# A change to a kernel

A Trainium2 kernel in Tile for eight cores. Each change is traced through the code before it is run; then its result is given, and at the end why.

## The inputs

From the reference program:

~~~python
kernel_name = 'mk_hybrid_d1_jaxref_r8_871ede'
~~~

The reference program's inputs, by name, type and shape, before any split over the cores:

~~~text
L0_attn_a_x: bfloat16 [16, 512, 128]
L0_attn_a_W: bfloat16 [384, 128]
L0_attn_a_b: bfloat16 [384]
L0_attn_b_Wqkv: bfloat16 [384, 128]
L0_attn_b_bqkv: bfloat16 [384]
L0_attn_b_Wout: bfloat16 [128, 128]
L0_attn_b_bout: bfloat16 [128]
L0_attn_b_proj: bfloat16 [16, 8, 64]
L0_ffn_router: bfloat16 [128, 8]
L0_ffn_experts_gate: bfloat16 [8, 128, 64]
L0_ffn_experts_up: bfloat16 [8, 128, 64]
L0_ffn_experts_down: bfloat16 [8, 64, 128]
L0_ffn_shared_gate: bfloat16 [128, 128]
L0_ffn_shared_up: bfloat16 [128, 128]
L0_ffn_shared_down: bfloat16 [128, 128]
~~~

## The kernel

This version passes the check below.

~~~python
from concourse import bass, mybir
F32 = mybir.dt.float32
BF16 = mybir.dt.bfloat16
AF = mybir.ActivationFunctionType
ALU = mybir.AluOpType
AX = mybir.AxisListType
EPS = 1e-5
DELTA = 1e-6
def input_shard_spec():
    return {"L0_attn_a_x": (("core_a", "core_b", "hbm"), None, None)}
class Net:
    def __init__(self, tc, ins, pools):
        self.tc, self.nc, self.ins = tc, tc.nc, {k: v[:] for k, v in ins.items()}
        self.const, self.work, self.small, self.big, self.sm = pools
    def setup(self):
        nc, ins, const = self.nc, self.ins, self.const
        self.xb = const.tile([128, 8, 128], BF16, name="xb")
        xr = ins["L0_attn_a_x"].flatten_outer_dims().rearrange("(n p) c -> p n c", p=128)
        for b in range(2):
            nc.sync.dma_start(out=self.xb[:, 4 * b : 4 * b + 4, :], in_=xr[:, 4 * b : 4 * b + 4, :])
        wa = const.tile([128, 3, 128], BF16, name="wa")
        nc.scalar.dma_start(out=wa[:], in_=ins["L0_attn_a_W"].rearrange("(n p) c -> p n c", p=128))
        ba = const.tile([128, 3], BF16, name="ba")
        nc.scalar.dma_start(out=ba[:], in_=ins["L0_attn_a_b"].rearrange("(n p) -> p n", p=128))
        wb = const.tile([128, 3, 128], BF16, name="wb")
        nc.scalar.dma_start(out=wb[:], in_=ins["L0_attn_b_Wqkv"].rearrange("(n p) c -> p n c", p=128))
        bb = const.tile([128, 3], BF16, name="bb")
        nc.scalar.dma_start(out=bb[:], in_=ins["L0_attn_b_bqkv"].rearrange("(n p) -> p n", p=128))
        self.router = const.tile([128, 8], BF16, name="router")
        nc.sync.dma_start(out=self.router[:], in_=ins["L0_ffn_router"])
        self.wg = const.tile([128, 8, 64], BF16, name="wg")
        nc.sync.dma_start(out=self.wg[:], in_=ins["L0_ffn_experts_gate"].rearrange("e h d -> h e d"))
        self.wu = const.tile([128, 8, 64], BF16, name="wu")
        nc.sync.dma_start(out=self.wu[:], in_=ins["L0_ffn_experts_up"].rearrange("e h d -> h e d"))
        wd0 = const.tile([128, 4, 128], BF16, name="wd0")
        nc.sync.dma_start(
            out=wd0[:], in_=ins["L0_ffn_experts_down"].flatten_outer_dims().rearrange("(n p) c -> p n c", p=128)
        )
        self.sg = const.tile([128, 128], BF16, name="sg")
        nc.sync.dma_start(out=self.sg[:], in_=ins["L0_ffn_shared_gate"])
        self.su = const.tile([128, 128], BF16, name="su")
        nc.sync.dma_start(out=self.su[:], in_=ins["L0_ffn_shared_up"])
        sd0 = const.tile([128, 128], BF16, name="sd0")
        nc.sync.dma_start(out=sd0[:], in_=ins["L0_ffn_shared_down"])
        wo = const.tile([128, 128], BF16, name="wo")
        nc.sync.dma_start(out=wo[:], in_=ins["L0_attn_b_Wout"])
        self.bout = const.tile([1, 128], BF16, name="bout")
        nc.sync.dma_start(out=self.bout[:], in_=ins["L0_attn_b_bout"].unsqueeze(0))
        pj = const.tile([128, 64], BF16, name="pj")
        nc.sync.dma_start(out=pj[:], in_=ins["L0_attn_b_proj"].flatten_outer_dims())
        self.ident = const.tile([128, 128], BF16, name="ident")
        nc.gpsimd.memset(self.ident[:], 0.0)
        nc.gpsimd.affine_select(
            out=self.ident[:], in_=self.ident[:], pattern=[[1, 128]], compare_op=ALU.not_equal,
            fill=1.0, base=0, channel_multiplier=-1,
        )
        self.mhalf = const.tile([128, 4], F32, name="mhalf")
        nc.gpsimd.memset(self.mhalf[:], -0.5)
        mask16 = const.tile([128, 16], F32, name="mask16")
        nc.gpsimd.memset(mask16[:], 1.0)
        nc.gpsimd.affine_select(
            out=mask16[:], in_=mask16[:], pattern=[[-8, 16]], compare_op=ALU.is_ge, fill=0.0, base=0, channel_multiplier=1
        )
        nc.gpsimd.affine_select(
            out=mask16[:], in_=mask16[:], pattern=[[8, 16]], compare_op=ALU.is_ge, fill=0.0, base=7, channel_multiplier=-1
        )
        self.maskm = const.tile([128, 4], F32, name="maskm")
        nc.vector.tensor_reduce(
            out=self.maskm[:], in_=mask16[:].rearrange("p (j m) -> p m j", m=4), axis=AX.X, op=ALU.add
        )
        self.tri = const.tile([128, 128], BF16, name="tri")
        nc.gpsimd.memset(self.tri[:], 1.0)
        nc.gpsimd.affine_select(
            out=self.tri[:], in_=self.tri[:], pattern=[[1, 128]], compare_op=ALU.is_ge, fill=0.0, base=0, channel_multiplier=-1
        )
        self.ones1 = const.tile([1, 128], BF16, name="ones1")
        nc.gpsimd.memset(self.ones1[:], 1.0)
        self.bd = const.tile([128, 2, 9], F32, name="bd")
        nc.gpsimd.memset(self.bd[:], 0.0)
        nc.gpsimd.memset(self.bd[0:64, 0, :], 1.0)
        nc.gpsimd.memset(self.bd[64:128, 1, :], 1.0)
        def aug(w, b, name):
            wm = const.tile([128, 3, 128], BF16, name=name)
            for n in range(3):
                nc.vector.tensor_scalar(
                    out=wm[:, n, 0:127], in0=w[:, n, 0:127], scalar1=w[:, n, 127:128], scalar2=None, op0=ALU.subtract
                )
            nc.vector.tensor_copy(out=wm[:, :, 127], in_=b[:])
            return wm
        wam = aug(wa, ba, "wam")
        wbm = aug(wb, bb, "wbm")
        pt = self.sm.tile([128, 512], BF16, name="pt", tag="sm")
        for n in range(3):
            nc.tensor.transpose(out=pt[:, n * 128 : (n + 1) * 128], in_=wam[:, n, :], identity=self.ident[:])
        nc.tensor.transpose(out=pt[:, 384:512], in_=wbm[:, 2, :], identity=self.ident[:])
        self.wT = const.tile([128, 4, 128], BF16, name="wT")
        nc.vector.tensor_copy(out=self.wT[:], in_=pt[:].rearrange("p (n c) -> p n c", n=4))
        self.wdn = const.tile([128, 4, 128], BF16, name="wdn")
        nc.gpsimd.tensor_scalar(out=self.wdn[:], in0=wd0[:], scalar1=0.5, scalar2=None, op0=ALU.mult)
        self.sdn = const.tile([128, 128], BF16, name="sdn")
        nc.gpsimd.tensor_scalar(out=self.sdn[:], in0=sd0[:], scalar1=0.5, scalar2=None, op0=ALU.mult)
        pt2 = self.sm.tile([128, 128], BF16, name="pt2", tag="sm")
        nc.tensor.transpose(out=pt2[:], in_=wo[:], identity=self.ident[:])
        self.woT = const.tile([128, 128], BF16, name="woT")
        nc.vector.tensor_copy(out=self.woT[:], in_=pt2[:])
        pbd = const.tile([128, 16, 64], BF16, name="pbd")
        nc.vector.tensor_tensor(
            out=pbd[:], in0=pj[:].unsqueeze(1).to_broadcast([128, 16, 64]),
            in1=mask16[:].unsqueeze(2).to_broadcast([128, 16, 64]), op=ALU.mult,
        )
        self.wqk = const.tile([128, 2, 1024], BF16, name="wqk")
        for n in range(2):
            pw = self.big.tile([128, 1024], F32, name="pw", tag="big")
            for hf in range(2):
                nc.tensor.matmul(
                    pw[:, hf * 512 : hf * 512 + 512], lhsT=wbm[:, n, :],
                    rhs=pbd[:, 8 * hf : 8 * hf + 8, :], start=True, stop=True,
                )
            nc.scalar.copy(out=self.wqk[:, n, :], in_=pw[:])
        self.cT, self.ci = [const.tile([128, 256], BF16, name=f"cT{n}") for n in range(3)], 0
        for t in self.cT:
            nc.gpsimd.memset(t[:], 0.0)
        self.sel = const.tile([128, 4, 128], BF16, name="sel")
        nc.gpsimd.memset(self.sel[:], 1.0)
        for base, cm, st in ((0, -64, 1), (63, 64, -1)):
            nc.gpsimd.affine_select(
                out=self.sel[:], in_=self.sel[:], pattern=[[128 * st, 4], [st, 128]], compare_op=ALU.is_ge, fill=0.0,
                base=base, channel_multiplier=cm,
            )
        self.x1 = const.tile([128, 8, 128], F32, name="x1")
        self.x2 = const.tile([128, 8, 128], F32, name="x2")
        self.x3 = const.tile([128, 8, 128], F32, name="x3")
        self.y = const.tile([128, 8, 128], BF16, name="y")
        self.va = [const.tile([128, 4, 16, 9], BF16, name=f"va{b}") for b in range(2)]
        for t in self.va:
            nc.gpsimd.memset(t[:, :, :, 8:9], 1.0)
        self.vb = [const.tile([128, 4, 16, 9], BF16, name=f"vb{b}") for b in range(2)]
        for t in self.vb:
            nc.gpsimd.memset(t[:, :, :, 8:9], 1.0)
        self.kT, self.qe, self.state = [None] * 2, [None] * 2, [None] * 2
    def ln(self, x, nb, augmented, tag):
        nc = self.nc
        st = self.small.tile([128, nb, 6], F32, name="st", tag="st" + tag)
        mv = self.small.tile([128, nb, 2], F32, name="mv", tag="mv" + tag)
        for b in range(nb):
            nc.vector.bn_stats(out=st[:, b, :], in_=x[:, b, :])
        for b in range(nb):
            nc.vector.bn_aggr(out=mv[:, b, :], in_=st[:, b, :])
        ve = self.small.tile([128, nb], F32, name="ve", tag="ve" + tag)
        nc.gpsimd.tensor_scalar(out=ve[:], in0=mv[:, :, 1], scalar1=EPS, scalar2=None, op0=ALU.add)
        rs = self.small.tile([128, nb], F32, name="rs", tag="rs" + tag)
        nc.gpsimd.tensor_tensor(out=rs[:], in0=ve[:], in1=self.mhalf[:, 0:nb], op=ALU.pow)
        nm = self.small.tile([128, nb], F32, name="nm", tag="nm" + tag)
        nc.vector.scalar_tensor_tensor(
            out=nm[:], in0=mv[:, :, 0], scalar=-1.0, in1=rs[:], op0=ALU.mult, op1=ALU.mult
        )
        xn = self.work.tile([128, nb, 128], BF16, name="xn", tag="xn" + tag)
        w = 127 if augmented else 128
        for b in range(nb):
            nc.gpsimd.tensor_scalar(
                out=xn[:, b, 0:w], in0=x[:, b, 0:w], scalar1=rs[:, b : b + 1], scalar2=nm[:, b : b + 1],
                op0=ALU.mult, op1=ALU.add,
            )
        if augmented:
            nc.gpsimd.memset(xn[:, :, 127:128], 1.0)
        pt = self.sm.tile([128, nb * 128], BF16, name="ptx", tag="sm")
        for b in range(nb):
            nc.tensor.transpose(out=pt[:, b * 128 : (b + 1) * 128], in_=xn[:, b, :], identity=self.ident[:])
        xt = self.work.tile([128, nb * 128], BF16, name="xt", tag="xt" + tag)
        nc.vector.tensor_copy(out=xt[:], in_=pt[:])
        return xt
    def qkv_a(self, b):
        nc = self.nc
        xt = self.ln(self.xb[:, 4 * b : 4 * b + 4, :], 4, True, "a")
        pq = self.sm.tile([128, 512], F32, name="pq", tag="sm")
        nc.tensor.matmul(pq[:], lhsT=self.wT[:, 0, :], rhs=xt[:], start=True, stop=True)
        qe = self.work.tile([128, 4, 512], BF16, name="qe", tag="qe")
        for m in range(4):
            if m % 2:
                nc.scalar.activation(out=qe[:, m, :], in_=pq[:], func=AF.Copy, scale=self.maskm[:, m : m + 1])
            else:
                nc.vector.tensor_scalar(
                    out=qe[:, m, :], in0=pq[:], scalar1=self.maskm[:, m : m + 1], scalar2=None, op0=ALU.mult
                )
        pk = self.sm.tile([128, 512], F32, name="pk", tag="sm")
        nc.tensor.matmul(pk[:], lhsT=self.wT[:, 1, :], rhs=xt[:], start=True, stop=True)
        kT = self.work.tile([128, 512], BF16, name="kT", tag="kT")
        nc.scalar.copy(out=kT[:], in_=pk[:])
        pv = self.sm.tile([128, 4, 16, 8], F32, name="pv", tag="sm")
        for j in range(4):
            nc.tensor.matmul(pv[:, j], lhsT=xt[:, j * 128 : j * 128 + 128], rhs=self.wT[:, 2, :], start=True, stop=True)
        nc.vector.tensor_copy(out=self.va[b][:, :, :, 0:8], in_=pv[:])
        self.qe[b], self.kT[b] = qe, kT
    def attn_a(self, b, i):
        nc = self.nc
        qe, kT, va = self.qe[b], self.kT[b], self.va[b]
        o = self.sm.tile([128, 16, 9], F32, name="o", tag="sm")
        for half in range(2):
            ps = []
            for j in range(i + 1):
                s = self.big.tile([128, 1024], F32, name="s", tag="big")
                for r in range(2):
                    p0 = 32 * (2 * half + r)
                    nc.tensor.matmul(
                        s[:, r * 512 : r * 512 + 512], lhsT=kT[p0 : p0 + 32, j * 128 : j * 128 + 128],
                        rhs=qe[p0 : p0 + 32, :, i * 128 : i * 128 + 128], start=True, stop=True,
                    )
                p = self.work.tile([128, 8, 128], BF16, name="p", tag="p", bufs=10)
                nc.scalar.activation(
                    out=p[:].rearrange("p h t -> p (h t)"), in_=s[:], func=AF.Exp, scale=8.0**-0.5
                )
                if j == i:
                    nc.gpsimd.affine_select(
                        out=p[:], in_=p[:], pattern=[[0, 8], [1, 128]], compare_op=ALU.is_ge, fill=0.0,
                        base=0, channel_multiplier=-1,
                    )
                ps.append(p)
            for hh in range(8):
                h = 8 * half + hh
                for j in range(i + 1):
                    nc.tensor.matmul(
                        o[:, h, :], lhsT=ps[j][:, hh, :], rhs=va[:, j, h, :], start=(j == 0), stop=(j == i)
                    )
        rec = self.small.tile([128, 16], F32, name="rec", tag="rec")
        nc.vector.reciprocal(out=rec[:], in_=o[:, :, 8])
        yt = self.work.tile([128, 16, 8], F32, name="yt", tag="yt")
        nc.vector.tensor_tensor(
            out=yt[:], in0=o[:, :, 0:8], in1=rec[:].unsqueeze(2).to_broadcast([128, 16, 8]), op=ALU.mult
        )
        n = 4 * b + i
        nc.gpsimd.tensor_tensor(
            out=self.x1[:, n, :], in0=yt[:].rearrange("p h d -> p (h d)"), in1=self.xb[:, n, :], op=ALU.add
        )
    def ffn(self, xi, xo, u):
        nc = self.nc
        xin = xi[:, 2 * u : 2 * u + 2, :]
        xt = self.ln(xin, 2, False, "f")
        lg = self.sm.tile([128, 2, 8], F32, name="lg", tag="sm")
        for b in range(2):
            nc.tensor.matmul(lg[:, b, :], lhsT=xt[:, b * 128 : b * 128 + 128], rhs=self.router[:], start=True, stop=True)
        mx = self.small.tile([128, 2, 8], F32, name="mx", tag="mx")
        for b in range(2):
            nc.vector.max(out=mx[:, b, :], in_=lg[:, b, :])
        d = self.small.tile([128, 2, 8], F32, name="d", tag="d")
        nc.vector.tensor_tensor(out=d[:], in0=lg[:], in1=mx[:, :, 0:1].to_broadcast([128, 2, 8]), op=ALU.subtract)
        mk = self.small.tile([128, 2, 8], F32, name="mk", tag="mk")
        nc.vector.tensor_tensor(out=mk[:], in0=lg[:], in1=mx[:, :, 1:2].to_broadcast([128, 2, 8]), op=ALU.is_ge)
        e = self.small.tile([128, 2, 8], F32, name="e", tag="e")
        nc.scalar.activation(out=e[:], in_=d[:], func=AF.Exp)
        sm = self.small.tile([128, 2], F32, name="sme", tag="sme")
        nc.vector.tensor_reduce(out=sm[:], in_=e[:], axis=AX.X, op=ALU.add)
        rs = self.small.tile([128, 2], F32, name="rse", tag="rse")
        nc.vector.reciprocal(out=rs[:], in_=sm[:])
        em = self.small.tile([128, 2, 8], F32, name="em", tag="em")
        nc.vector.tensor_tensor(out=em[:], in0=e[:], in1=mk[:], op=ALU.mult)
        cf = self.small.tile([128, 2, 8], BF16, name="cf", tag="cf")
        nc.vector.tensor_tensor(
            out=cf[:], in0=em[:], in1=rs[:].unsqueeze(2).to_broadcast([128, 2, 8]), op=ALU.mult
        )
        g = self.big.tile([128, 4, 256], F32, name="g", tag="big")
        for c in range(4):
            nc.tensor.matmul(g[:, c, :], lhsT=self.wg[:, 2 * c : 2 * c + 2, :], rhs=xt[:], start=True, stop=True)
        th = self.work.tile([128, 4, 256], BF16, name="th", tag="th")
        nc.scalar.activation(out=th[:], in_=g[:], func=AF.Tanh, scale=0.5)
        a = self.work.tile([128, 4, 256], BF16, name="a", tag="a")
        nc.vector.scalar_tensor_tensor(out=a[:], in0=th[:], scalar=1.0, in1=g[:], op0=ALU.add, op1=ALU.mult)
        up = self.big.tile([128, 4, 256], F32, name="up", tag="big")
        for c in range(4):
            nc.tensor.matmul(up[:, c, :], lhsT=self.wu[:, 2 * c : 2 * c + 2, :], rhs=xt[:], start=True, stop=True)
        a2 = self.work.tile([128, 4, 256], BF16, name="a2", tag="a2")
        nc.vector.tensor_tensor(out=a2[:], in0=a[:], in1=up[:], op=ALU.mult)
        cb = self.big.tile([128, 4, 256], F32, name="cb", tag="big")
        pc = self.sm.tile([8, 256], BF16, name="pc", tag="sm")
        for b in range(2):
            nc.tensor.transpose(out=pc[:, b * 128 : b * 128 + 128], in_=cf[:, b, :], identity=self.ident[:])
        ct = self.cT[self.ci % len(self.cT)]
        self.ci += 1
        nc.vector.tensor_copy(out=ct[0:8, :], in_=pc[:])
        for c in range(4):
            nc.tensor.matmul(cb[:, c, :], lhsT=self.sel[:, c, :], rhs=ct[:], start=True, stop=True)
        hr = self.work.tile([128, 4, 256], BF16, name="hr", tag="hr")
        nc.vector.tensor_tensor(out=hr[:], in0=a2[:], in1=cb[:], op=ALU.mult)
        gs = self.sm.tile([128, 2, 256], F32, name="gs", tag="sm")
        nc.tensor.matmul(gs[:, 0, :], lhsT=self.sg[:], rhs=xt[:], start=True, stop=True)
        nc.tensor.matmul(gs[:, 1, :], lhsT=self.su[:], rhs=xt[:], start=True, stop=True)
        ths = self.work.tile([128, 256], BF16, name="ths", tag="ths")
        nc.scalar.activation(out=ths[:], in_=gs[:, 0, :], func=AF.Tanh, scale=0.5)
        as_ = self.work.tile([128, 256], BF16, name="as_", tag="as_")
        nc.vector.scalar_tensor_tensor(out=as_[:], in0=ths[:], scalar=1.0, in1=gs[:, 0, :], op0=ALU.add, op1=ALU.mult)
        hs = self.work.tile([128, 256], BF16, name="hs", tag="hs")
        nc.vector.tensor_tensor(out=hs[:], in0=as_[:], in1=gs[:, 1, :], op=ALU.mult)
        po = self.sm.tile([128, 2, 128], F32, name="po", tag="sm")
        for b in range(2):
            t = slice(b * 128, b * 128 + 128)
            nc.tensor.matmul(po[:, b, :], lhsT=hs[:, t], rhs=self.sdn[:], start=True, stop=False)
            for c in range(4):
                nc.tensor.matmul(po[:, b, :], lhsT=hr[:, c, t], rhs=self.wdn[:, c, :], start=False, stop=(c == 3))
        nc.vector.tensor_tensor(out=xo[:, 2 * u : 2 * u + 2, :], in0=po[:], in1=xin, op=ALU.add)
    def attn_b(self, u):
        nc = self.nc
        b, half_seq = u // 2, u % 2
        xin = self.x2[:, 2 * u : 2 * u + 2, :]
        xt = self.ln(xin, 2, True, "b")
        vb = self.vb[b][:, 2 * half_seq : 2 * half_seq + 2]
        pv = self.sm.tile([128, 2, 16, 8], F32, name="pvb", tag="sm")
        for c in range(2):
            nc.tensor.matmul(pv[:, c], lhsT=xt[:, c * 128 : c * 128 + 128], rhs=self.wT[:, 3, :], start=True, stop=True)
        nc.scalar.copy(out=vb[:, :, :, 0:8], in_=pv[:])
        feats = []
        for n in range(2):
            f = self.work.tile([128, 8, 256], BF16, name=f"f{n}", tag=f"f{n}")
            for hf in range(2):
                pf = self.big.tile([128, 4, 256], F32, name="pf", tag="big")
                for c in range(4):
                    w0 = (4 * hf + c) * 128
                    nc.tensor.matmul(pf[:, c, :], lhsT=self.wqk[:, n, w0 : w0 + 128], rhs=xt[:], start=True, stop=True)
                nc.scalar.activation(out=f[:, 4 * hf : 4 * hf + 4, :], in_=pf[:], func=AF.Relu)
            feats.append(f)
        qf, kf = feats
        kt = self.work.tile([128, 2, 1024], BF16, name="kt", tag="kt")
        for c in range(2):
            pf = self.big.tile([128, 1024], F32, name="pkt", tag="big")
            for hf in range(2):
                nc.tensor.matmul(
                    pf[:, hf * 512 : hf * 512 + 512], lhsT=xt[:, c * 128 : c * 128 + 128],
                    rhs=self.wqk[:, 1, hf * 512 : hf * 512 + 512], start=True, stop=True,
                )
            nc.scalar.activation(out=kt[:, c, :], in_=pf[:], func=AF.Relu)
        pt = None
        cx = self.work.tile([128, 2, 16, 8], BF16, name="cx", tag="cx")
        for c in range(2):
            first = half_seq == 0 and c == 0
            last = half_seq == 1 and c == 1
            t = slice(c * 128, c * 128 + 128)
            aws = []
            for hf in range(2):
                pa = self.big.tile([128, 2, 4, 128], F32, name="pa", tag="big")
                for pr in range(4):
                    for par in range(2):
                        p0 = 64 * par
                        nc.tensor.matmul(
                            pa[:, par, pr, :], lhsT=kf[p0 : p0 + 64, 4 * hf + pr, t],
                            rhs=qf[p0 : p0 + 64, 4 * hf + pr, t], start=True, stop=True,
                        )
                aw = self.work.tile([128, 2, 4, 128], BF16, name="aw", tag="aw")
                nc.vector.tensor_tensor(
                    out=aw[:].rearrange("p a b t -> p (a b) t"), in0=pa[:].rearrange("p a b t -> p (a b) t"),
                    in1=self.tri[:].unsqueeze(1).to_broadcast([128, 8, 128]), op=ALU.mult,
                )
                aws.append(aw)
            o = self.sm.tile([128, 16, 9], F32, name="ob", tag="sm")
            for pr in range(8):
                if not first:
                    nc.tensor.matmul(
                        o[:, 2 * pr : 2 * pr + 2, :], lhsT=qf[:, pr, t], rhs=self.state[b][1][:, pr],
                        start=True, stop=False,
                    )
                for par in range(2):
                    nc.tensor.matmul(
                        o[:, 2 * pr + par, :], lhsT=aws[pr // 4][:, par, pr % 4, :], rhs=vb[:, c, 2 * pr + par, :],
                        start=first, stop=first or par == 1,
                    )
            if not last:
                sp = self.sm.tile([128, 8, 2, 9], F32, name="sp", tag="sm")
                for pr in range(8):
                    nc.tensor.matmul(
                        sp[:, pr], lhsT=kt[:, c, pr * 128 : pr * 128 + 128], rhs=vb[:, c, 2 * pr : 2 * pr + 2, :],
                        start=True, stop=True,
                    )
                sf = self.work.tile([128, 8, 18], F32, name="sf", tag="sf")
                spv = sp[:].rearrange("p a b d -> p a (b d)")
                if first:
                    nc.vector.tensor_copy(out=sf[:], in_=spv)
                else:
                    nc.vector.tensor_tensor(out=sf[:], in0=spv, in1=self.state[b][0][:], op=ALU.add)
                sb = self.work.tile([128, 8, 2, 9], BF16, name="sb", tag="sb")
                nc.gpsimd.tensor_tensor(
                    out=sb[:].rearrange("p a b d -> p a (b d)"), in0=sf[:],
                    in1=self.bd[:].rearrange("p b d -> p (b d)").unsqueeze(1).to_broadcast([128, 8, 18]), op=ALU.mult,
                )
                self.state[b] = (sf, sb)
            nrm = self.small.tile([128, 16], F32, name="nrm", tag="nrm")
            nc.vector.tensor_scalar(out=nrm[:], in0=o[:, :, 8], scalar1=DELTA, scalar2=None, op0=ALU.add)
            rec = self.small.tile([128, 16], F32, name="recb", tag="recb")
            nc.vector.reciprocal(out=rec[:], in_=nrm[:])
            nc.vector.tensor_tensor(
                out=cx[:, c], in0=o[:, :, 0:8], in1=rec[:].unsqueeze(2).to_broadcast([128, 16, 8]), op=ALU.mult
            )
        pt = self.sm.tile([128, 256], BF16, name="ptc", tag="sm")
        for c in range(2):
            nc.tensor.transpose(
                out=pt[:, c * 128 : c * 128 + 128], in_=cx[:, c].rearrange("p h d -> p (h d)"), identity=self.ident[:]
            )
        ct = self.work.tile([128, 256], BF16, name="ct", tag="ct")
        nc.vector.tensor_copy(out=ct[:], in_=pt[:])
        po = self.sm.tile([128, 2, 128], F32, name="pob", tag="sm")
        for c in range(2):
            nc.tensor.matmul(po[:, c, :], lhsT=ct[:, c * 128 : c * 128 + 128], rhs=self.woT[:], start=True, stop=False)
            nc.tensor.matmul(po[:, c, :], lhsT=self.ones1[:], rhs=self.bout[:], start=False, stop=True)
        nc.vector.tensor_tensor(out=self.x3[:, 2 * u : 2 * u + 2, :], in0=po[:], in1=xin, op=ALU.add)
def kernel(tc, ins, outs):
    nc = tc.nc
    with (
        tc.sbuf_pool(name="const", bufs=1) as const,
        tc.sbuf_pool(name="work", bufs=2) as work,
        tc.sbuf_pool(name="pp", bufs=2) as pp,
        tc.sbuf_pool(name="small", bufs=3) as small,
        tc.psum_pool(name="big", bufs=3) as big,
        tc.psum_pool(name="sm", bufs=2) as sm,
    ):
        del pp
        net = Net(tc, ins, (const, work, small, big, sm))
        work_tile = work.tile
        net.setup()
        net.qkv_a(0)
        net.qkv_a(1)
        for b in range(2):
            for i in range(4):
                net.attn_a(b, i)
            for u in (2 * b, 2 * b + 1):
                net.ffn(net.x1, net.x2, u)
                net.attn_b(u)
                net.ffn(net.x3, net.y, u)
        every = const.tile([128, 8, 8, 128], BF16, name="every")
        with tc.collective(replica_groups=[list(range(8))], shared_outs=[every[:]], sems=1) as cc:
            (recv,) = cc.sems
            inc = cc.remote_dma_broadcast_einops(
                every[:].rearrange("p r n c -> p r (n c)"), net.y[:].rearrange("p n c -> p (n c)"),
                remote_sem=recv, repeat="R p f -> S p R f",
            )
            cc.wait_inc(recv, inc, acquire=[every[:]])
        outv = outs[0][:].flatten_outer_dims().rearrange("(m p) c -> p m c", p=128)
        ev = every[:].rearrange("p r n c -> p (r n) c")
        for q in range(4):
            eng = nc.sync if q % 2 == 0 else nc.scalar
            eng.dma_start(out=outv[:, 16 * q : 16 * q + 16, :], in_=ev[:, 16 * q : 16 * q + 16, :])
~~~

## The check

Each version is built for the chip and then run in the instruction-level simulator with its race detector on. The run must end, and the outputs must be finite and agree with the reference within bounds. A version can fail by a data race, a semaphore race, a deadlock, NaN or inf, wrong values, a read of memory that it has not written, or a refusal by the build. The simulator fills memory that was never written with NaN and refuses most reads of bytes that still belong to an earlier tile. Tile gives a tile its slot at its first write; tiles of one tag take their slots in the order in which the code first writes them, while other ready work may be reordered; a deadlock over slots is found when the kernel is built.

## Change 1, to the kernel above

~~~diff
--- before.py
+++ after.py
@@ -12,12 +12,13 @@
     def __init__(self, tc, ins, pools):
         self.tc, self.nc, self.ins = tc, tc.nc, {k: v[:] for k, v in ins.items()}
         self.const, self.work, self.small, self.big, self.sm = pools
+        self.wide_ok = False
     def setup(self):
         nc, ins, const = self.nc, self.ins, self.const
-        self.xb = const.tile([128, 8, 128], BF16, name="xb")
+        self.xb = const.tile([128, 2, 4, 128], BF16, name="xb")
         xr = ins["L0_attn_a_x"].flatten_outer_dims().rearrange("(n p) c -> p n c", p=128)
         for b in range(2):
-            nc.sync.dma_start(out=self.xb[:, 4 * b : 4 * b + 4, :], in_=xr[:, 4 * b : 4 * b + 4, :])
+            nc.sync.dma_start(out=self.xb[:, b], in_=xr[:, 4 * b : 4 * b + 4, :])
         wa = const.tile([128, 3, 128], BF16, name="wa")
         nc.scalar.dma_start(out=wa[:], in_=ins["L0_attn_a_W"].rearrange("(n p) c -> p n c", p=128))
         ba = const.tile([128, 3], BF16, name="ba")
@@ -127,14 +128,14 @@
                 out=self.sel[:], in_=self.sel[:], pattern=[[128 * st, 4], [st, 128]], compare_op=ALU.is_ge, fill=0.0,
                 base=base, channel_multiplier=cm,
             )
-        self.x1 = const.tile([128, 8, 128], F32, name="x1")
-        self.x2 = const.tile([128, 8, 128], F32, name="x2")
-        self.x3 = const.tile([128, 8, 128], F32, name="x3")
-        self.y = const.tile([128, 8, 128], BF16, name="y")
+        self.x1 = const.tile([128, 2, 4, 128], F32, name="x1")
+        self.x2 = const.tile([128, 2, 4, 128], F32, name="x2")
+        self.x3 = const.tile([128, 2, 4, 128], F32, name="x3")
+        self.y = const.tile([128, 2, 4, 128], BF16, name="y")
         self.va = [const.tile([128, 4, 16, 9], BF16, name=f"va{b}") for b in range(2)]
         for t in self.va:
             nc.gpsimd.memset(t[:, :, :, 8:9], 1.0)
-        self.vb = [const.tile([128, 4, 16, 9], BF16, name=f"vb{b}") for b in range(2)]
+        self.vb = [const.tile([128, 2, 16, 9], BF16, name=f"vb{b}") for b in range(2)]
         for t in self.vb:
             nc.gpsimd.memset(t[:, :, :, 8:9], 1.0)
         self.kT, self.qe, self.state = [None] * 2, [None] * 2, [None] * 2
@@ -147,7 +148,7 @@
         for b in range(nb):
             nc.vector.bn_aggr(out=mv[:, b, :], in_=st[:, b, :])
         ve = self.small.tile([128, nb], F32, name="ve", tag="ve" + tag)
-        nc.gpsimd.tensor_scalar(out=ve[:], in0=mv[:, :, 1], scalar1=EPS, scalar2=None, op0=ALU.add)
+        nc.vector.tensor_scalar(out=ve[:], in0=mv[:, :, 1], scalar1=EPS, scalar2=None, op0=ALU.add)
         rs = self.small.tile([128, nb], F32, name="rs", tag="rs" + tag)
         nc.gpsimd.tensor_tensor(out=rs[:], in0=ve[:], in1=self.mhalf[:, 0:nb], op=ALU.pow)
         nm = self.small.tile([128, nb], F32, name="nm", tag="nm" + tag)
@@ -169,9 +170,22 @@
         xt = self.work.tile([128, nb * 128], BF16, name="xt", tag="xt" + tag)
         nc.vector.tensor_copy(out=xt[:], in_=pt[:])
         return xt
+    def wide(self, mm, ev):
+        if self.wide_ok:
+            t = self.big.tile([128, 4, 256], F32, name="wd", tag="big")
+            for k in range(4):
+                mm(t[:, k, :], k)
+            ev(t[:], 0, 4)
+        else:
+            for h in range(2):
+                t = self.sm.tile([128, 2, 256], F32, name="wn", tag="sm")
+                for k in range(2):
+                    mm(t[:, k, :], 2 * h + k)
+                ev(t[:], 2 * h, 2 * h + 2)
     def qkv_a(self, b):
         nc = self.nc
-        xt = self.ln(self.xb[:, 4 * b : 4 * b + 4, :], 4, True, "a")
+        xt = self.ln(self.xb[:, b], 4, True, "a")
+        yield 4.0
         pq = self.sm.tile([128, 512], F32, name="pq", tag="sm")
         nc.tensor.matmul(pq[:], lhsT=self.wT[:, 0, :], rhs=xt[:], start=True, stop=True)
         qe = self.work.tile([128, 4, 512], BF16, name="qe", tag="qe")
@@ -191,10 +205,11 @@
             nc.tensor.matmul(pv[:, j], lhsT=xt[:, j * 128 : j * 128 + 128], rhs=self.wT[:, 2, :], start=True, stop=True)
         nc.vector.tensor_copy(out=self.va[b][:, :, :, 0:8], in_=pv[:])
         self.qe[b], self.kT[b] = qe, kT
+        yield 2.0
     def attn_a(self, b, i):
         nc = self.nc
         qe, kT, va = self.qe[b], self.kT[b], self.va[b]
-        o = self.sm.tile([128, 16, 9], F32, name="o", tag="sm")
+        o = self.sm.tile([128, 16, 9], F32, name="o", tag="o", bufs=1)
         for half in range(2):
             ps = []
             for j in range(i + 1):
@@ -205,7 +220,7 @@
                         s[:, r * 512 : r * 512 + 512], lhsT=kT[p0 : p0 + 32, j * 128 : j * 128 + 128],
                         rhs=qe[p0 : p0 + 32, :, i * 128 : i * 128 + 128], start=True, stop=True,
                     )
-                p = self.work.tile([128, 8, 128], BF16, name="p", tag="p", bufs=10)
+                p = self.work.tile([128, 8, 128], BF16, name="p", tag="p", bufs=12)
                 nc.scalar.activation(
                     out=p[:].rearrange("p h t -> p (h t)"), in_=s[:], func=AF.Exp, scale=8.0**-0.5
                 )
@@ -215,6 +230,7 @@
                         base=0, channel_multiplier=-1,
                     )
                 ps.append(p)
+                yield 1.0
             for hh in range(8):
                 h = 8 * half + hh
                 for j in range(i + 1):
@@ -227,14 +243,15 @@
         nc.vector.tensor_tensor(
             out=yt[:], in0=o[:, :, 0:8], in1=rec[:].unsqueeze(2).to_broadcast([128, 16, 8]), op=ALU.mult
         )
-        n = 4 * b + i
         nc.gpsimd.tensor_tensor(
-            out=self.x1[:, n, :], in0=yt[:].rearrange("p h d -> p (h d)"), in1=self.xb[:, n, :], op=ALU.add
-        )
+            out=self.x1[:, b, i, :], in0=yt[:].rearrange("p h d -> p (h d)"), in1=self.xb[:, b, i, :], op=ALU.add
+        )
+        yield 0.1
     def ffn(self, xi, xo, u):
         nc = self.nc
-        xin = xi[:, 2 * u : 2 * u + 2, :]
+        xin = xi[:, :, u, :]
         xt = self.ln(xin, 2, False, "f")
+        yield 3.0
         lg = self.sm.tile([128, 2, 8], F32, name="lg", tag="sm")
         for b in range(2):
             nc.tensor.matmul(lg[:, b, :], lhsT=xt[:, b * 128 : b * 128 + 128], rhs=self.router[:], start=True, stop=True)
@@ -257,29 +274,35 @@
         nc.vector.tensor_tensor(
             out=cf[:], in0=em[:], in1=rs[:].unsqueeze(2).to_broadcast([128, 2, 8]), op=ALU.mult
         )
-        g = self.big.tile([128, 4, 256], F32, name="g", tag="big")
-        for c in range(4):
-            nc.tensor.matmul(g[:, c, :], lhsT=self.wg[:, 2 * c : 2 * c + 2, :], rhs=xt[:], start=True, stop=True)
         th = self.work.tile([128, 4, 256], BF16, name="th", tag="th")
-        nc.scalar.activation(out=th[:], in_=g[:], func=AF.Tanh, scale=0.5)
         a = self.work.tile([128, 4, 256], BF16, name="a", tag="a")
-        nc.vector.scalar_tensor_tensor(out=a[:], in0=th[:], scalar=1.0, in1=g[:], op0=ALU.add, op1=ALU.mult)
-        up = self.big.tile([128, 4, 256], F32, name="up", tag="big")
-        for c in range(4):
-            nc.tensor.matmul(up[:, c, :], lhsT=self.wu[:, 2 * c : 2 * c + 2, :], rhs=xt[:], start=True, stop=True)
         a2 = self.work.tile([128, 4, 256], BF16, name="a2", tag="a2")
-        nc.vector.tensor_tensor(out=a2[:], in0=a[:], in1=up[:], op=ALU.mult)
-        cb = self.big.tile([128, 4, 256], F32, name="cb", tag="big")
+        hr = self.work.tile([128, 4, 256], BF16, name="hr", tag="hr")
+        def mm_g(ap, c):
+            nc.tensor.matmul(ap, lhsT=self.wg[:, 2 * c : 2 * c + 2, :], rhs=xt[:], start=True, stop=True)
+        def ev_g(t, k0, k1):
+            nc.scalar.activation(out=th[:, k0:k1], in_=t, func=AF.Tanh, scale=0.5)
+            nc.vector.scalar_tensor_tensor(
+                out=a[:, k0:k1], in0=th[:, k0:k1], scalar=1.0, in1=t, op0=ALU.add, op1=ALU.mult
+            )
+        def mm_u(ap, c):
+            nc.tensor.matmul(ap, lhsT=self.wu[:, 2 * c : 2 * c + 2, :], rhs=xt[:], start=True, stop=True)
+        def ev_u(t, k0, k1):
+            nc.vector.tensor_tensor(out=a2[:, k0:k1], in0=a[:, k0:k1], in1=t, op=ALU.mult)
+        self.wide(mm_g, ev_g)
+        yield 2.0
+        self.wide(mm_u, ev_u)
+        yield 2.0
         pc = self.sm.tile([8, 256], BF16, name="pc", tag="sm")
         for b in range(2):
             nc.tensor.transpose(out=pc[:, b * 128 : b * 128 + 128], in_=cf[:, b, :], identity=self.ident[:])
         ct = self.cT[self.ci % len(self.cT)]
         self.ci += 1
         nc.vector.tensor_copy(out=ct[0:8, :], in_=pc[:])
-        for c in range(4):
-            nc.tensor.matmul(cb[:, c, :], lhsT=self.sel[:, c, :], rhs=ct[:], start=True, stop=True)
-        hr = self.work.tile([128, 4, 256], BF16, name="hr", tag="hr")
-        nc.vector.tensor_tensor(out=hr[:], in0=a2[:], in1=cb[:], op=ALU.mult)
+        def mm_c(ap, c):
+            nc.tensor.matmul(ap, lhsT=self.sel[:, c, :], rhs=ct[:], start=True, stop=True)
+        def ev_c(t, k0, k1):
+            nc.vector.tensor_tensor(out=hr[:, k0:k1], in0=a2[:, k0:k1], in1=t, op=ALU.mult)
         gs = self.sm.tile([128, 2, 256], F32, name="gs", tag="sm")
         nc.tensor.matmul(gs[:, 0, :], lhsT=self.sg[:], rhs=xt[:], start=True, stop=True)
         nc.tensor.matmul(gs[:, 1, :], lhsT=self.su[:], rhs=xt[:], start=True, stop=True)
@@ -289,19 +312,24 @@
         nc.vector.scalar_tensor_tensor(out=as_[:], in0=ths[:], scalar=1.0, in1=gs[:, 0, :], op0=ALU.add, op1=ALU.mult)
         hs = self.work.tile([128, 256], BF16, name="hs", tag="hs")
         nc.vector.tensor_tensor(out=hs[:], in0=as_[:], in1=gs[:, 1, :], op=ALU.mult)
+        yield 1.5
+        self.wide(mm_c, ev_c)
+        yield 2.0
         po = self.sm.tile([128, 2, 128], F32, name="po", tag="sm")
         for b in range(2):
             t = slice(b * 128, b * 128 + 128)
             nc.tensor.matmul(po[:, b, :], lhsT=hs[:, t], rhs=self.sdn[:], start=True, stop=False)
             for c in range(4):
                 nc.tensor.matmul(po[:, b, :], lhsT=hr[:, c, t], rhs=self.wdn[:, c, :], start=False, stop=(c == 3))
-        nc.vector.tensor_tensor(out=xo[:, 2 * u : 2 * u + 2, :], in0=po[:], in1=xin, op=ALU.add)
+        nc.vector.tensor_tensor(out=xo[:, :, u, :], in0=po[:], in1=xin, op=ALU.add)
+        yield 1.5
     def attn_b(self, u):
         nc = self.nc
-        b, half_seq = u // 2, u % 2
-        xin = self.x2[:, 2 * u : 2 * u + 2, :]
+        first, last = u == 0, u == 3
+        xin = self.x2[:, :, u, :]
         xt = self.ln(xin, 2, True, "b")
-        vb = self.vb[b][:, 2 * half_seq : 2 * half_seq + 2]
+        yield 3.0
+        vb = self.vb[u % 2]
         pv = self.sm.tile([128, 2, 16, 8], F32, name="pvb", tag="sm")
         for c in range(2):
             nc.tensor.matmul(pv[:, c], lhsT=xt[:, c * 128 : c * 128 + 128], rhs=self.wT[:, 3, :], start=True, stop=True)
@@ -310,54 +338,58 @@
         for n in range(2):
             f = self.work.tile([128, 8, 256], BF16, name=f"f{n}", tag=f"f{n}")
             for hf in range(2):
-                pf = self.big.tile([128, 4, 256], F32, name="pf", tag="big")
-                for c in range(4):
+                def mm_f(ap, c, n=n, hf=hf):
                     w0 = (4 * hf + c) * 128
-                    nc.tensor.matmul(pf[:, c, :], lhsT=self.wqk[:, n, w0 : w0 + 128], rhs=xt[:], start=True, stop=True)
-                nc.scalar.activation(out=f[:, 4 * hf : 4 * hf + 4, :], in_=pf[:], func=AF.Relu)
+                    nc.tensor.matmul(ap, lhsT=self.wqk[:, n, w0 : w0 + 128], rhs=xt[:], start=True, stop=True)
+                def ev_f(t, k0, k1, f=f, hf=hf):
+                    nc.scalar.activation(out=f[:, 4 * hf + k0 : 4 * hf + k1, :], in_=t, func=AF.Relu)
+                self.wide(mm_f, ev_f)
+                yield 1.5
             feats.append(f)
         qf, kf = feats
-        kt = self.work.tile([128, 2, 1024], BF16, name="kt", tag="kt")
-        for c in range(2):
-            pf = self.big.tile([128, 1024], F32, name="pkt", tag="big")
-            for hf in range(2):
-                nc.tensor.matmul(
-                    pf[:, hf * 512 : hf * 512 + 512], lhsT=xt[:, c * 128 : c * 128 + 128],
-                    rhs=self.wqk[:, 1, hf * 512 : hf * 512 + 512], start=True, stop=True,
-                )
-            nc.scalar.activation(out=kt[:, c, :], in_=pf[:], func=AF.Relu)
-        pt = None
+        if not last:
+            kt = self.work.tile([128, 2, 1024], BF16, name="kt", tag="kt")
+            for c in range(2):
+                def mm_k(ap, k, c=c):
+                    nc.tensor.matmul(
+                        ap, lhsT=xt[:, c * 128 : c * 128 + 128], rhs=self.wqk[:, 1, k * 256 : k * 256 + 256],
+                        start=True, stop=True,
+                    )
+                def ev_k(t, k0, k1, c=c):
+                    nc.scalar.activation(
+                        out=kt[:, c, k0 * 256 : k1 * 256], in_=t.rearrange("p a b -> p (a b)"), func=AF.Relu
+                    )
+                self.wide(mm_k, ev_k)
+            yield 2.0
         cx = self.work.tile([128, 2, 16, 8], BF16, name="cx", tag="cx")
         for c in range(2):
-            first = half_seq == 0 and c == 0
-            last = half_seq == 1 and c == 1
             t = slice(c * 128, c * 128 + 128)
-            aws = []
+            aw = self.work.tile([128, 2, 2, 4, 128], BF16, name="aw", tag="aw")
             for hf in range(2):
-                pa = self.big.tile([128, 2, 4, 128], F32, name="pa", tag="big")
+                pas = [self.sm.tile([128, 4, 128], F32, name="pa", tag="sm") for _ in range(2)]
                 for pr in range(4):
                     for par in range(2):
                         p0 = 64 * par
                         nc.tensor.matmul(
-                            pa[:, par, pr, :], lhsT=kf[p0 : p0 + 64, 4 * hf + pr, t],
+                            pas[par][:, pr, :], lhsT=kf[p0 : p0 + 64, 4 * hf + pr, t],
                             rhs=qf[p0 : p0 + 64, 4 * hf + pr, t], start=True, stop=True,
                         )
-                aw = self.work.tile([128, 2, 4, 128], BF16, name="aw", tag="aw")
-                nc.vector.tensor_tensor(
-                    out=aw[:].rearrange("p a b t -> p (a b) t"), in0=pa[:].rearrange("p a b t -> p (a b) t"),
-                    in1=self.tri[:].unsqueeze(1).to_broadcast([128, 8, 128]), op=ALU.mult,
-                )
-                aws.append(aw)
+                for par in range(2):
+                    nc.vector.tensor_tensor(
+                        out=aw[:, hf, par], in0=pas[par][:],
+                        in1=self.tri[:].unsqueeze(1).to_broadcast([128, 4, 128]), op=ALU.mult,
+                    )
+            yield 2.5
             o = self.sm.tile([128, 16, 9], F32, name="ob", tag="sm")
             for pr in range(8):
                 if not first:
                     nc.tensor.matmul(
-                        o[:, 2 * pr : 2 * pr + 2, :], lhsT=qf[:, pr, t], rhs=self.state[b][1][:, pr],
+                        o[:, 2 * pr : 2 * pr + 2, :], lhsT=qf[:, pr, t], rhs=self.state[c][1][:, pr],
                         start=True, stop=False,
                     )
                 for par in range(2):
                     nc.tensor.matmul(
-                        o[:, 2 * pr + par, :], lhsT=aws[pr // 4][:, par, pr % 4, :], rhs=vb[:, c, 2 * pr + par, :],
+                        o[:, 2 * pr + par, :], lhsT=aw[:, pr // 4, par, pr % 4, :], rhs=vb[:, c, 2 * pr + par, :],
                         start=first, stop=first or par == 1,
                     )
             if not last:
@@ -372,13 +404,13 @@
                 if first:
                     nc.vector.tensor_copy(out=sf[:], in_=spv)
                 else:
-                    nc.vector.tensor_tensor(out=sf[:], in0=spv, in1=self.state[b][0][:], op=ALU.add)
+                    nc.vector.tensor_tensor(out=sf[:], in0=spv, in1=self.state[c][0][:], op=ALU.add)
                 sb = self.work.tile([128, 8, 2, 9], BF16, name="sb", tag="sb")
                 nc.gpsimd.tensor_tensor(
                     out=sb[:].rearrange("p a b d -> p a (b d)"), in0=sf[:],
                     in1=self.bd[:].rearrange("p b d -> p (b d)").unsqueeze(1).to_broadcast([128, 8, 18]), op=ALU.mult,
                 )
-                self.state[b] = (sf, sb)
+                self.state[c] = (sf, sb)
             nrm = self.small.tile([128, 16], F32, name="nrm", tag="nrm")
             nc.vector.tensor_scalar(out=nrm[:], in0=o[:, :, 8], scalar1=DELTA, scalar2=None, op0=ALU.add)
             rec = self.small.tile([128, 16], F32, name="recb", tag="recb")
@@ -386,6 +418,7 @@
             nc.vector.tensor_tensor(
                 out=cx[:, c], in0=o[:, :, 0:8], in1=rec[:].unsqueeze(2).to_broadcast([128, 16, 8]), op=ALU.mult
             )
+            yield 1.5
         pt = self.sm.tile([128, 256], BF16, name="ptc", tag="sm")
         for c in range(2):
             nc.tensor.transpose(
@@ -397,35 +430,57 @@
         for c in range(2):
             nc.tensor.matmul(po[:, c, :], lhsT=ct[:, c * 128 : c * 128 + 128], rhs=self.woT[:], start=True, stop=False)
             nc.tensor.matmul(po[:, c, :], lhsT=self.ones1[:], rhs=self.bout[:], start=False, stop=True)
-        nc.vector.tensor_tensor(out=self.x3[:, 2 * u : 2 * u + 2, :], in0=po[:], in1=xin, op=ALU.add)
+        nc.vector.tensor_tensor(out=self.x3[:, :, u, :], in0=po[:], in1=xin, op=ALU.add)
+        yield 1.5
+def run(tasks):
+    done, live, pending = {}, [], list(tasks)
+    now = 0.0
+    while pending or live:
+        for t in list(pending):
+            if all(d in done for d in t[1]):
+                pending.remove(t)
+                live.append([max([done[d] for d in t[1]], default=0.0), len(tasks) - len(pending), t[0], t[2]()])
+        live.sort(key=lambda x: x[:2])
+        cur = live[0]
+        now = cur[0]
+        try:
+            cur[0] += next(cur[3])
+        except StopIteration:
+            live.pop(0)
+            done[cur[2]] = now
 def kernel(tc, ins, outs):
     nc = tc.nc
     with (
         tc.sbuf_pool(name="const", bufs=1) as const,
         tc.sbuf_pool(name="work", bufs=2) as work,
-        tc.sbuf_pool(name="pp", bufs=2) as pp,
         tc.sbuf_pool(name="small", bufs=3) as small,
-        tc.psum_pool(name="big", bufs=3) as big,
-        tc.psum_pool(name="sm", bufs=2) as sm,
+        tc.psum_pool(name="big", bufs=2) as big,
+        tc.psum_pool(name="sm", bufs=3) as sm,
     ):
-        del pp
         net = Net(tc, ins, (const, work, small, big, sm))
-        work_tile = work.tile
         net.setup()
-        net.qkv_a(0)
-        net.qkv_a(1)
-        for b in range(2):
-            for i in range(4):
-                net.attn_a(b, i)
-            for u in (2 * b, 2 * b + 1):
-                net.ffn(net.x1, net.x2, u)
-                net.attn_b(u)
-                net.ffn(net.x3, net.y, u)
+        tasks = [("q0", [], lambda: net.qkv_a(0)), ("q1", [], lambda: net.qkv_a(1))]
+        prev = "q1"
+        for i in range(4):
+            for b in range(2):
+                tasks.append((f"A{b}{i}", [prev], lambda b=b, i=i: net.attn_a(b, i)))
+                prev = f"A{b}{i}"
+        def after(gen):
+            yield from gen
+        for u in range(4):
+            tasks.append((f"F{u}", [f"A0{u}", f"A1{u}"], lambda u=u: net.ffn(net.x1, net.x2, u)))
+            tasks.append((f"B{u}", [f"F{u}"] + ([f"B{u-1}"] if u else []), lambda u=u: net.attn_b(u)))
+            tasks.append((f"G{u}", [f"B{u}"], lambda u=u: net.ffn(net.x3, net.y, u)))
+        def a_done():
+            net.wide_ok = True
+            yield 0.0
+        tasks.append(("Adone", [prev], a_done))
+        run(tasks)
         every = const.tile([128, 8, 8, 128], BF16, name="every")
         with tc.collective(replica_groups=[list(range(8))], shared_outs=[every[:]], sems=1) as cc:
             (recv,) = cc.sems
             inc = cc.remote_dma_broadcast_einops(
-                every[:].rearrange("p r n c -> p r (n c)"), net.y[:].rearrange("p n c -> p (n c)"),
+                every[:].rearrange("p r n c -> p r (n c)"), net.y[:].rearrange("p b n c -> p (b n c)"),
                 remote_sem=recv, repeat="R p f -> S p R f",
             )
             cc.wait_inc(recv, inc, acquire=[every[:]])
~~~

### Trace

1. Hunks in order.
 - `wide_ok`; `xb`, `x1`, `x2`, `x3` and `y` become [128, 2, 4, 128], and the `xb` loads index by `b`.
 - `vb` tiles shrink to [128, 2, 16, 9].
 - `ve` moves from gpsimd to vector.
 - New `wide`: one `big` tile, or two `sm` tiles.
 - `qkv_a`, `attn_a`, `ffn` and `attn_b` become generators. `o` gets tag "o" with bufs=1, and `p` gets bufs=12.
 - `ffn` and `attn_b` index `xi[:, :, u, :]`, so `u` is now a 128-token block and the inner index is the batch.
 - `attn_b`: `first, last = u == 0, u == 3`; `kt` only when not last; `aw` becomes one tile; two `pa` tiles come from tag "sm"; the state is kept per `c`.
 - `run` interleaves tasks; PSUM pools become big=2, sm=3; the broadcast rearranges `p b n c`.

2. PSUM space. `big` tiles are 1024 fp32, 4 KiB, two banks: 2 × 2 = 4. `sm` takes 3 banks; its largest tiles (`wn`, `pa`, `pv`) are 2 KiB. "o" is 16·9·4 = 576 bytes, padded to one bank. The total is 4 + 3 + 1 = 8 banks, which is exactly what the Trainium skill gives per partition. No refusal there.

3. Do the new layouts name the same tokens? Row block n = 4b + i of `xr` lands at `xb[:, b, i]`. `x1[:, b, i, :]` is written by `attn_a(b, i)`. `ffn` at u takes blocks (0,u) and (1,u), and waits for `A0{u}` and `A1{u}`. The broadcast's `(b n c)` has the old flat order. The shapes of `xin`, [128, 2, 128], match `po`. Closed by `xo=...[:, :, u, :]` using the same index.

4. `ve` on vector reads SBUF `mv` and writes SBUF fp32, which is legal. Its reader on gpsimd gets its wait from the tile dependency. `ev_*` put PSUM operands on vector and scalar only; none goes to gpsimd, which has no PSUM port.

5. `wide`: each 256-column matmul is its own start/stop group, two per bank. The second start clears the bank's written bits, not its data, and neither region accumulates afterwards, so the values survive. In the narrow form each `wn` is evacuated by `ev` before the next pair. `ev_g` has scalar then vector read the same tile; vector needs `th`, so they are ordered.

6. `pas`: two `sm` tiles are first written as pa0 then pa1 by the pr/par loop, and each is evacuated by its vector multiply. Three slots hold the pair. For the second `hf`, pa0 takes the third slot, and pa1 waits for an earlier `pa` whose readers do not depend on it. The `aw` index [hf, par, pr] agrees with `aw[:, pr // 4, par, pr % 4, :]`.

7. "o" with bufs=1: the A tasks are chained through `prev`, so one `attn_a` is traced at a time. Its `o` is released after `rec` and `yt`, neither of which needs the next `o`. `p`: at most 4 per half, with 12 slots. `qe` and `kT`: two batches, two slots. All closed.

8. Now the recurrent state. `vb[u % 2]` keeps its ones column, because only 0:8 is rewritten. The tile dependencies order reuse two blocks later. `B{u}` depends on `B{u-1}`, so `self.state[c]` exists in Python before it is read; u = 0 has `first` true for both batches.

9. How many `sf` tiles must be live? The allocation is unchanged: `sf = self.work.tile([128, 8, 18], F32, name="sf", tag="sf")`, in `sbuf_pool(name="work", bufs=2)`, so two slots.
 In the earlier version one batch ran through its blocks: sf0 in slot 0; sf1 in slot 1, reading sf0; sf2 in slot 0 after sf1's add was done, reading sf1. Two sufficed.
 In the new version:
 - u=0, c=0: `tensor_copy` writes S00, slot 0; `self.state[0]` keeps it.
 - u=0, c=1: `tensor_copy` writes S01, slot 1; `self.state[1]` keeps it.
 - u=1, c=0: `tensor_tensor(out=sf[:], in0=spv, in1=self.state[c][0][:], op=ALU.add)` is the first write of S10 and a read of S00.

10. Can either slot become free before that add? S00's last reader is that same add, so its release follows the add. S01's last reader is the add at u=1, c=1, which is the first write of S11. S11 follows S10 in the tag's order, and would need a slot too. So the add needs a slot that only it or a later instruction can release: a cycle. `last` does not skip it, since u = 1 is not 3. Reordering other work does not help, because no other instruction can release either tile.

11. Does `sb` have the same fault? S00's `sb` is last read by the `o` matmuls at u=1, c=0, before the new `sb` is written, and those matmuls do not depend on the new one. Two slots pass there.

12. Remaining places. Concurrent `ffn` tasks share two-slot tags `xtf`, `th`, `a`, `a2`, `hr`. Each tile's readers depend on its own chain, and `hr` is now first written after two or more yields; interleaving could add slot pressure, but nothing certain is visible. `cT` has three rotating tiles, ordered by dependencies. SBUF growth is about 4 KiB for `p`, with `vb` shrinking; `aws` held two 2 KiB tiles and the new `aw` is 4 KiB × 2, small growth again.

13. Weighing. Layout, PSUM capacity and written-bit use hold. The `sf` tag, with two batches' running sums kept alive in two slots while the update writes a third tile, cannot be scheduled on any order. It is met at block u=1, batch 0, when slots are assigned during the build, before any simulation. The forecast is a deadlock over slots.

Verdict before the run: it deadlocks (chance of passing: 4 in 100).

### Result

The version deadlocked.

~~~text
concourse.bass_interp.DeadlockException: Deadlock detected!
Tile sf_1682 (needed by I-1683, InstTensorTensor from kernel.py::407) is waiting for a slot of tag 'sf' (without tag= or offset=, a tile's tag is its name) of pool 'work' (bufs=2); all of that tag's slots are held by sf_1116, sf_1251.
If the tiles on a line above must be live at the same time, raise bufs= for their tag or give some of them another tag.
Core 0, ins I-1685, InstTensorTensor from kernel.py::409 deadlocked waiting for instruction I-1683, InstTensorTensor from kernel.py::407 to complete in instruction I-1685
Core 0, ins I-1763, InstTensorTensor from kernel.py::407 deadlocked waiting for instruction I-1683, InstTensorTensor from kernel.py::407 to start in instruction I-1763
Core 0, ins I-1765, InstTensorTensor from kernel.py::409 deadlocked waiting for instruction I-1763, InstTensorTensor from kernel.py::407 to complete in instruction I-1765
Core 0, ins I-1765, InstTensorTensor from kernel.py::409 deadlocked waiting for instruction I-1685, InstTensorTensor from kernel.py::409 to start in instruction I-1765
Core 0, ins I-1961, InstMatmult from kernel.py::386 deadlocked waiting for instruction I-1685, InstTensorTensor from kernel.py::409 to complete in instruction I-1961
Core 0, ins I-1962, InstMatmult from kernel.py::391 deadlocked waiting for instruction I-1961, InstMatmult from kernel.py::386 to start in instruction I-1962
Core 0, ins I-1963, InstMatmult from kernel.py::391 deadlocked waiting for instruction I-1962, InstMatmult from kernel.py::391 to start in instruction I-1963
Core 0, ins I-1963, InstMatmult from kernel.py::391 deadlocked waiting for instruction I-1961, InstMatmult from kernel.py::386 to start in instruction I-1963
Core 0, ins I-1964, InstMatmult from kernel.py::386 deadlocked waiting for instruction I-1685, InstTensorTensor from kernel.py::409 to complete in instruction I-1964
Core 0, ins I-1964, InstMatmult from kernel.py::386 deadlocked wai
~~~

## Trying a fix

Steps 9 and 10 found it: `sf_1682` is S10, its writer I-1683 (line 407) is the add, and `sf_1116` and `sf_1251` are S00 and S01, holding both slots of `work`. A third `sf` slot is one cure, another tag for some of the tiles would be another; step 11 rightly clears `sb`.

~~~diff
--- before.py
+++ after.py
@@ -400,5 +400,5 @@
                         start=True, stop=True,
                     )
-                sf = self.work.tile([128, 8, 18], F32, name="sf", tag="sf")
+                sf = self.work.tile([128, 8, 18], F32, name="sf", tag="sf", bufs=3)
                 spv = sp[:].rearrange("p a b d -> p a (b d)")
                 if first:
~~~

S10 takes the third slot, its add frees S00 for S11, and S11's add frees S01 for S20; three suffice at every block. The cost is 576 bytes per partition. By the yields of `run`, at most two `ffn` tasks overlap (`F0` with `F1`, `G0` with `F3`), so two `xtf` slots hold, and `attn_b` tasks are chained. What remains is pressure on the three `sm` slots, or a race hidden so far. Chance of passing: 88 in 100.

The patched version passed the check.

The run confirms that a third `sf` slot ends the deadlock and that `sb` passes with two slots; no check reported a second fault in the simulator, though the patched version was not run on a chip. The patch cures the fault, adds no ordering and gives up no part of the change. The cost is the 576 bytes per partition.

## Why change 1 failed

The rule that decides the case comes from the message and the code: a tag needs at least as many slots as it has tiles that must be live together, counting the tile that an update writes while it reads the old one.

Before the change one batch ran to its end before the next, so an old and a new sum were the only live tiles, and `bufs=2` sufficed.

On a chip. The build stops while the instructions are being ordered, so no program exists and nothing reaches a chip.

The trace in hindsight. The forecast of the trace was right. Step 10 decided it, on the slot count of step 9, and both hold.

Step 12 left open whether the interleaved `ffn` tasks strain the two-slot tags such as `hr` and `a2`. The patched version keeps those tags and that interleaving and passes, so they cause no slot cycle there. It also keeps the layouts, the PSUM pools and the single `o` slot of steps 2, 3 and 7.

Step 11, that `sb` fits two slots, is borne out as well: the patched version leaves `sb` with the two slots of `work`.

To carry over. When a loop over independent sequences is reordered so that several carried states are alive at once, count the live tiles of each state's tag at the first update, including the new tile that is written while its predecessor is read. A tag with one slot per sequence leaves no slot for an update that reads the old tile while it writes the new one.
